# A change to a kernel

A Trainium2 kernel in raw Bass. Each change is traced through the code before it is run; then its result is given, and at the end why.

## The inputs

From the reference program:

~~~python
kernel_name = 'mk_conv_preact_d4_conv_nchw64_r2_196aa5'
~~~

The reference program's inputs, by name, type and shape:

~~~text
x: float32 [4, 32, 64, 64]
L0_conv_W: float32 [1, 1, 9216, 16]
L0_conv_pw: float32 [16, 32, 1, 1]
L0_conv_pb: float32 [16]
L0_conv_cw: float32 [16, 16, 3, 3]
L0_conv_cb: float32 [16]
L1_conv_weights: float32 [32, 32, 9]
L1_conv_tap_offsets: float32 [9, 2]
L2_conv_gk1: float32 [4, 16, 32, 4, 4]
L2_conv_gk2: float32 [4, 1, 16, 1, 1]
L2_conv_w1: float32 [4, 32, 32, 3, 3]
L2_conv_b1: float32 [4, 32]
L2_conv_gamma1: float32 [4, 32]
L2_conv_beta1: float32 [4, 32]
L2_conv_w2: float32 [4, 32, 32, 3, 3]
L2_conv_b2: float32 [4, 32]
L2_conv_gamma2: float32 [4, 32]
L2_conv_beta2: float32 [4, 32]
L3_conv_w1: float32 [10, 32, 32, 3, 3]
L3_conv_w2: float32 [10, 32, 32, 3, 3]
L3_conv_alpha: float32 [10]
L3_conv_bn1_gamma: float32 [32]
L3_conv_bn1_beta: float32 [32]
L3_conv_bn1_mean: float32 [32]
L3_conv_bn1_var: float32 [32]
L3_conv_bn2_gamma: float32 [32]
L3_conv_bn2_beta: float32 [32]
L3_conv_bn2_mean: float32 [32]
L3_conv_bn2_var: float32 [32]
~~~

## The kernel

This version passes the check below. Parts that the changes do not touch are left out, as marked.

~~~python
from contextlib import ExitStack
import concourse.bass as bass
from concourse import mybir
F32 = mybir.dt.float32
F32R = mybir.dt.float32r
I32 = mybir.dt.int32
ALU = mybir.AluOpType
ACT = mybir.ActivationFunctionType
AX = mybir.AxisListType
B, C, H, W = 4, 32, 64, 64
P = B * C
PIX = H * W
# ... lines 13 to 18 stand in the diff
CH = 512
NCH = PIX // CH
CR = CH // W
EPS = 1e-5
NT = H * PW // P
STRIP_T = 5
SL = STRIP_T * P
S0 = SL + 2 * PW
TIT = 2 * STRIP_T
STEPS = NT // TIT
REST = NT - STEPS * TIT
NDMA = 21
# ... lines 31 to 37 stand in the diff
FAR = H + 1
FROWS = 2 * FAR + H + 1
# ... lines 40 to 59 stand in the diff
        cursor = [nc.sbuf_base]
        def sb(name, shape, dt=F32, at=None):
            size = 4
            for n in shape[1:]:
                size *= n
            size = -(-size // 32) * 32
            if at is None:
                at = -(-cursor[0] // 32) * 32
                cursor[0] = at + size
            return nc.alloc_sbuf_tensor_at(name, shape, dt, offset=at), at, at + size
        def sem(name):
            return ctx.enter_context(nc.semaphore(name))
        X = sb("X", [P, PIX])[0]
        U, u_at, _ = sb("U", [P, PIX])
        IMG, img_at, _ = sb("IMG", [P, PH * PW])
        PAR = sb("PAR", [P, NPAR])[0]
        ST = sb("ST", [P, NCH, 6])[0]
        MV = sb("MV", [P, 2])[0]
# ... lines 78 to 84 stand in the diff
        CX = sb("CX", [P, TAPS])[0]
        XG = sb("XG", [P, 1])[0]
        CT = sb("CT", [P, TAPS])[0]
        OFF = sb("OFF", [P, 4, 2 * TAPS])[0]
        OFI = sb("OFI", [P, 2 * TAPS], I32)[0]
        FARN = sb("FARN", [P, 1], I32)[0]
# ... lines 91 to 101 stand in the diff
        HI = sb("HI", [P, PH * PW], F32R)[0]
        LO = sb("LO", [P, PH * PW], F32R)[0]
        P1 = sb("P1", [P, PH * PW])[0]
# ... lines 105 to 108 left out
        WB = sb("WB", [P, 3, CH], F32R)[0]
        WC = sb("WC", [96, CH], F32R)[0]
        PT, pt_at, _ = sb("PT", [P, 4 * CH + 64])
# ... lines 112 to 135 stand in the diff
        Q2 = sb("Q2", [P, 8, NE])[0]
        NA = sb("NA", [P, NE, 3])[0]
        AS = sb("AS", [P, 3])[0]
        OT = [sb(f"OT{i}", [P, CH])[0] for i in range(4)]
# ... lines 140 to 146 left out
        ps = [ctx.enter_context(nc.psum_tensor(f"ps{i}", [P, CH], F32)) for i in range(8)]
        x_in = [sem(f"x_in{i}") for i in range(4)]
        w_pw, w_cw, w_main, w_par, w_l1, w_l2, w_l3 = (sem(f"w_{n}") for n in ("pw", "cw", "main", "par", "l1", "l2", "l3"))
# ... lines 150 to 155 stand in the diff
        var_ready = sem("var_ready")
        rstd_ready = sem("rstd_ready")
        coef_ready = sem("coef_ready")
# ... lines 159 to 176 left out
        x1_done = sem("x1_done")
        image_by_vector = sem("image_by_vector")
        image_by_scalar = sem("image_by_scalar")
        stack_pads_zeroed = sem("stack_pads_zeroed")
        stack1_by_vector = sem("stack1_by_vector")
        stack1_by_scalar = sem("stack1_by_scalar")
        stack1_by_dma = [sem(f"stack1_by_dma{i}") for i in range(2)]
        conv1_done = sem("conv1_done")
        x2_done = sem("x2_done")
        norm2_done = sem("norm2_done")
        masked_conv1_done = sem("masked_conv1_done")
        bn1_ready = sem("bn1_ready")
        masked_conv2_done = sem("masked_conv2_done")
        bn_input_ready = sem("bn_input_ready")
# ... lines 191 to 208 stand in the diff
        z_sum_added = sem("z_sum_added")
        max_sum_done = sem("max_sum_done")
        minus_z_ready = sem("minus_z_ready")
        z_row6_done = sem("z_row6_done")
        conv4_done = sem("conv4_done")
        affine4_done = sem("affine4_done")
        out_rows_done = sem("out_rows_done")
        x3_shifted = sem("x3_shifted")
        out_written = [sem(f"out_written{i}") for i in range(4)]
        stats1_done = sem("stats1_done")
        averaged = sem("averaged")
        block0_in_sbuf = sem("block0_in_sbuf")
# ... lines 221 to 228 left out
        def rows(ap, r, n, c=1, w=W):
            return ap[:, r * PW:(r + n) * PW].rearrange("p (r c) -> p r c", c=PW)[:, :, c:c + w]
        def para_rows(q, h):
            return PARA[:, 16 * q * PW:16 * (q + 1) * PW].rearrange("p (r h c) -> p r h c", h=2, c=PW)[:, :, h, 0:W]
        def pw_bank(k):
# ... lines 234 to 244 stand in the diff
            for i in range(4):
                sp.dma_start(X[:, i * 1024:(i + 1) * 1024], x[:, i * 1024:(i + 1) * 1024]).then_inc(x_in[i], 16)
            sp.dma_start(PAR[:, :], par).then_inc(w_par, 16)
            sp.wait_ge(zeroed, Z_DIAG)
            for b in range(B):
                sp.dma_start(PWB[32 * b:32 * b + 32, :, b, :], pw).then_inc(w_pw, 16)
            for b in range(B):
                lo, up = slice(16 * b, 16 * b + 16), slice(64 + 16 * b, 80 + 16 * b)
                for p, slot, h, dy in ((lo, 0, 0, 0), (up, 0, 0, 1), (up, 0, 1, 0), (lo, 3, 0, 2), (lo, 3, 1, 1), (up, 3, 1, 2)):
                    sp.dma_start(CWB[p, slot:slot + 3, h, b, :], cw[:, dy, :, :]).then_inc(w_cw, 16)
# ... lines 255 to 274 left out
            def repeat_hi(half, n, count):
                m = n + 2 * PW
                sp.wait_ge(strip_hi[half], 16 * 12 * count)
                sp.dma_start(LS[half][0:96, :, 0:m].bitcast(F32), HS[half][0:96, :, 0:m].bitcast(F32)).then_inc(strip_ready[half], 16)
            for half in range(2):
                sp.wait_ge(hi_done, half + 2)
                stack_hi(half, half, SL)
                sp.wait_ge(lo_done, half + 2)
                stack_lo(half, half, SL)
                if half:
                    sp.wait_ge(lo_done, NCH)
# ... lines 286 to 296 stand in the diff
                for half in range(2):
                    s = 2 * it + half
                    sp.wait_ge(tile_done, (2 * it + half - 1) * B * STRIP_T)
# ... lines 300 to 303 left out
            sp.wait_ge(tile_done, (2 * STEPS - 1) * B * STRIP_T)
# ... lines 305 to 308 left out
            def copy_rows(img, groups, r0, r1, ready):
                n = (r1 - r0 - 1) * PW + W
                for b in range(B):
                    for g in range(groups):
                        a = r0 * PW
                        sp.dma_start(SK[32 * g:32 * g + 32, b, a:a + n], img[32 * b:32 * b + 32, a + g:a + g + n]).then_inc(ready, 16)
            sp.wait_ge(zeroed, Z_IMAGE)
            sp.wait_ge(image_by_vector, 2)
            sp.wait_ge(image_by_scalar, 2)
            copy_rows(IMG, 4, 19, 43, stack1_by_dma[0])
# ... lines 319 to 336 stand in the diff
        def _(gp):
            n = [0]
            def step(ins):
                n[0] += 1
                ins.then_inc(pool_step, 1)
                gp.wait_ge(pool_step, n[0])
            gp.memset(PWB[:, :, :, :], 0.0).then_inc(zeroed, 1)
            gp.memset(CWB[:, :, :, :], 0.0).then_inc(zeroed, 1)
            gp.memset(P1[:, :], 0.0).then_inc(zeroed, 1)
            gp.memset(PARA[:, :].rearrange("p (r c) -> p r c", c=PW)[:, :, W:PW], 0.0).then_inc(para_pads, 1)
            def clear_border(m):
                gp.memset(m[:, 0:PW + 1].bitcast(F32), 0.0).then_inc(zeroed, 1)
                gp.memset(m[:, PW + W + 1:(H + 1) * PW + W + 1].bitcast(F32).rearrange("p (r c) -> p r c", c=PW)[:, :, 0:PW - W], 0.0).then_inc(zeroed, 1)
                gp.memset(m[:, (H + 1) * PW + 1:PH * PW].bitcast(F32), 0.0).then_inc(zeroed, 1)
            clear_border(HI)
            clear_border(LO)
            gp.memset(MHALF[:, :], -0.5).then_inc(zeroed, 1)
# ... lines 354 to 361 stand in the diff
                gp.tensor_tensor(RS[:, :], VE[:, :], MHALF[:, 0:1], ALU.pow).then_inc(rstd_ready, 1)
                gp.wait_ge(rstd_ready, k)
            rstd(1)
            for k in range(NCH):
                gp.wait_ge(hi_done, k + 1)
                gp.tensor_tensor(rows(LO, 1 + k * CR, CR), U[:, k * CH:(k + 1) * CH].rearrange("p (r c) -> p r c", c=W),
                                 rows(HI, 1 + k * CR, CR).bitcast(F32), ALU.subtract).then_inc(lo_done, 1)
            step(gp.memset(AVG[:, :, :], 0.0))
            for b in range(B):
                step(gp.affine_select(out=AVG[:, :, :], in_=AVG[:, :, :], compare_op=ALU.not_equal, fill=1.0 / B,
                                      base=-32 * b, pattern=[[0, B], [-1, C]], channel_multiplier=1))
# ... lines 373 to 420 left out
            for y in range(4):
                step(gp.tensor_tensor(WT[:, :, :], W1R[:, :, :], CO[:, y:y + 1, :].broadcast_to([P, C, TAPS]), ALU.mult))
                for k in range(1, TAPS):
# ... lines 424 to 435 stand in the diff
                step(gp.tensor_tensor(sc, sc, MHALF[:, 0:1], ALU.pow))
                step(gp.tensor_tensor(sc, sc, PAR[:, g:g + 1], ALU.mult))
# ... lines 438 to 444 stand in the diff
                gp.memset(sk[:, :, :, 0:1], 0.0).then_inc(stack_pads_zeroed, 1)
                gp.memset(sk[:, :, :, W - last:W], 0.0).then_inc(stack_pads_zeroed, 1)
            gp.wait_ge(tile_done, 132)
            clear_pads(2)
            clear_border(IMG)
            gp.wait_ge(zeroed, Z_IMAGE)
            rstd(2)
            gp.wait_ge(far_known, 1)
# ... lines 453 to 479 stand in the diff
                gp.tensor_tensor(T2[e][:, 0:6 * W], U[:, 0:6 * W], Z[:, e, 0:6 * W], ALU.add)
                gp.tensor_tensor(T2[e][:, 6 * W:7 * W], U[:, (H - 1) * W:PIX], Z[:, e, 7 * W:8 * W], ALU.add).then_inc(first_rows_added, 1)
            xp = X[:, (H - 1 - PROWS) * W:(H - 1) * W].rearrange("p (r c) -> p r c", c=W)[:, :, 1:W - 1]
            for e in range(NE):
# ... lines 484 to 486 left out
                gp.tensor_tensor(xp, xp, RR[e % 2][:, :].rearrange("p (r c) -> p r c", c=W - 2), ALU.add).then_inc(pool_rows_added, 1)
            rstd(4)
        @block.scalar
        def _(act):
# ... lines 491 to 497 left out
            for k in range(NCH):
                act.wait_ge(pw_conv_done, k + 1)
                act.activation(rows(P1[0:64, :], 1 + k * CR, CR), pw_bank(k)[0:64, :].rearrange("p (r c) -> p r c", c=W), ACT.Relu,
                               bias=PAR[0:64, PB:PB + 1]).then_inc(p1_lower_done, 1)
                if k + 2 < NCH:
                    hi(k + 2)
            for q in range(4):
                act.wait_ge(para_conv_done, q + 1)
                act.activation(para_rows(q, 0), ps[4 + q % 2][0:64, :].rearrange("p (r c) -> p r c", c=W), ACT.Identity,
                               bias=PAR[0:64, CB:CB + 1]).then_inc(para_even_done, 1)
            with act.Fori(0, STEPS) as it:
                for pair in range(STRIP_T):
                    act.wait_ge(sums_transposed, it * TIT + 2 * pair + 2)
                    act.activation(P1[:, bass.ds(it * 2 * SL + pair * 2 * P, 2 * P)], pair_bank(pair), ACT.Copy).then_inc(block0_in_sbuf, 1)
            for pair in range(2):
                g = STEPS * TIT + 2 * pair
                n = min(2, NT - g)
                act.wait_ge(sums_transposed, g + n)
                act.activation(P1[:, g * P:(g + n) * P], pair_bank(pair)[:, 0:n * P], ACT.Copy).then_inc(block0_in_sbuf, 1)
# ... lines 517 to 527 stand in the diff
                        ins = norm(SK[32 * g:32 * g + 32, b, (1 + r0) * PW:(1 + r1) * PW].rearrange("p (r c) -> p r c", c=PW)[:, :, col0:col0 + width],
                                   r0, r1, slice(32 * b, 32 * b + 32), pixel0, pixel0 + width)
# ... lines 530 to 552 stand in the diff
                act.activation(Z[:, e, :], ps[e][:, :], ACT.Identity, bias=Q2[:, 6, e:e + 1], scale=Q2[:, 5, e:e + 1]).then_inc(z_done, 1)
            act.wait_ge(minus_z_ready, 1)
            up = U[:, (H - 1 - PROWS) * W:(H - 1) * W].rearrange("p (r c) -> p r c", c=W)[:, :, 1:W - 1]
            for e in range(NE):
                if e >= 2:
                    act.wait_ge(pool_rows_added, e - 1)
                act.activation(RR[e % 2][:, :].rearrange("p (r c) -> p r c", c=W - 2), up, ACT.Relu, bias=Z6[:, e, 1:2]).then_inc(pool_relu_done, 1)
            act.wait_ge(max_sum_done, 1)
            xe = X[:, 6 * W:(H - 1) * W].rearrange("p (r c) -> p r c", c=W)
            act.activation(xe[:, :, 0:1], xe[:, :, 0:1], ACT.Identity, bias=AS[:, 0:1]).then_inc(z_sum_added, 1)
            act.activation(xe[:, :, W - 1:W], xe[:, :, W - 1:W], ACT.Identity, bias=AS[:, 2:3]).then_inc(z_sum_added, 1)
            for i, (r0, r1) in enumerate(PARTS):
# ... lines 565 to 581 stand in the diff
            for k in range(NCH):
                pe.wait_ge(norm0_done, k + 1)
# ... lines 584 to 586 left out
                pe.matmul(pw_bank(k)[:, :], PWB[:, :, :, :], U[:, k * CH:(k + 1) * CH], start=True, stop=True).then_inc(pw_conv_done, 1)
            pe.wait_ge(w_cw, 16 * 6 * B)
            for q in range(4):
                pe.wait_ge(p1_lower_done, min(2 * q + 3, NCH))
# ... lines 591 to 610 left out
            def tile(half, t, b):
                px = lambda s, off, k=P: s[half][0:k, b, off + t * P:off + (t + 1) * P]
                for dy in range(3):
                    pe.matmul(ps[b][:, :], px(HS, dy * PW), WA[:, dy, :], start=(dy == 0), stop=False)
                    pe.matmul(ps[b][:, :], px(LS, dy * PW), WB[:, dy, :], start=False, stop=False)
                pe.matmul(ps[b][:, :], px(TS, 0, 96), WC[:, :], start=False, stop=True).then_inc(tile_done, 1)
# ... lines 617 to 646 left out
            def conv(k, wt, slots, done):
                for y in range(slots):
                    for b in range(B):
                        ins = pe.matmul(ps[k % 4][32 * b:32 * b + 32, :], wt(y), rows(SK[:, b, :], k * CR + y, CR, 0),
                                        start=(y == 0), stop=(y == slots - 1))
                ins.then_inc(done, 1)
            def engine_rows(k, ev, ea):
                if k < 2:
                    pe.wait_ge(ev, k + 1)
                    pe.wait_ge(ea, k + 1)
            pe.wait_ge(far_known, 1)
            far = pe.value_load(FARN[0:1, 0:1], min_val=0, max_val=1)
            with pe.If(far > 0):
                with pe.Fori(0, TAPS) as tap:
                    with pe.Fori(0, NCH) as k:
                        pe.wait_ge(far_window, tap * NCH + k + 1)
# ... lines 663 to 666 left out
            for k in range(NCH):
                engine_rows(k, stack1_by_vector, stack1_by_scalar)
                if k in (2, 5):
                    pe.wait_ge(stack1_by_dma[k // 5], 16 * 16)
# ... lines 671 to 709 stand in the diff
            def step(ins):
                n[0] += 1
                ins.then_inc(vector_step, 1)
                ve.wait_ge(vector_step, n[0])
            def coefs(k):
                step(ve.bn_aggr(MV[:, :], ST[:, :, :]))
                ve.tensor_scalar(VE[:, :], MV[:, 1:2], EPS, None, ALU.add).then_inc(var_ready, 1)
# ... lines 717 to 787 left out
            finish_chunk(NCH - 1)
            ve.wait_ge(stats1_done, NCH)
# ... lines 790 to 799 stand in the diff
                        ins = norm(SK[32 * g:32 * g + 32, b, (1 + r0) * PW:(1 + r1) * PW].rearrange("p (r c) -> p r c", c=PW)[:, :, col0:col0 + width],
                                   r0, r1, slice(32 * b, 32 * b + 32), pixel0, pixel0 + width)
# ... lines 802 to 811 stand in the diff
            ve.wait_ge(image_by_scalar, 3)
            ve.wait_ge(far_known, 1)
            far = ve.value_load(FARN[0:1, 0:1], min_val=0, max_val=1)
            with ve.If(far > 0):
                ve.memset(FE[:, :], 0.0).then_inc(far_image, 1)
                ve.memset(FS[:, :, :], 0.0).then_inc(far_image, 1)
                ve.memset(FB[:, :, :], 0.0).then_inc(far_image, 1)
                ve.wait_ge(far_image, 3)
                norm(rows(FE, FAR + 1, H), 0, H).then_inc(far_image, 1)
                ve.wait_ge(far_image, 4)
                with ve.Fori(0, TAPS) as tap:
                    row0 = ve.value_load(OFI[0:1, bass.ds(tap, 1)], min_val=0, max_val=2 * FAR)
                    col0 = ve.value_load(OFI[0:1, bass.ds(tap + TAPS, 1)], min_val=0, max_val=2 * FAR)
# ... lines 825 to 830 left out
                    with ve.Fori(0, NCH) as k:
# ... lines 832 to 838 left out
                        ve.tensor_tensor(xs, ps[7][:, :], xs, ALU.add).then_inc(far_added, 1)
                        ve.wait_ge(far_added, tap * NCH + k + 1)
                ve.memset(CX[:, :], 0.0).then_inc(far_over, 1)
            for k in range(NCH):
                ve.wait_ge(conv1_done, k + 1)
                xs = X[:, k * CH:(k + 1) * CH]
                ve.tensor_tensor(xs, ps[k % 4][:, :], xs, ALU.add).then_inc(x2_done, 1)
                ve.wait_ge(x2_done, k + 1)
                ins = ve.bn_stats(ST[:, k, :], xs)
# ... lines 848 to 862 stand in the diff
            ve.tensor_scalar(Q2[:, 7, 0:1], M2[:, 0, 1:2], EPS, None, ALU.add).then_inc(bn_input_ready, 1)
            step(ve.tensor_tensor(M2[:, 1, 0:1], M2[:, 0, 0:1], PAR[:, B1:B1 + 1], ALU.add))
            step(ve.tensor_tensor(M2[:, 1, 1:2], PAR[:, B1:B1 + 1], M2[:, 1, 0:1], ALU.subtract))
            ve.wait_ge(bn_power_done, 1)
            step(ve.tensor_tensor(Q2[:, 7, 2:3], Q2[:, 7, 1:2], PAR[:, G1:G1 + 1], ALU.mult))
# ... lines 868 to 884 stand in the diff
            step(ins)
            for i in (0, 2, 3, 5):
# ... lines 887 to 891 left out
            ve.tensor_copy(Q2[:, 0, :], M2[:, :, 0]).then_inc(bn_input_ready, 1)
# ... lines 893 to 941 left out
            ve.wait_ge(pool_rows_added, NE)
            for k in range(3, NCH):
# ... lines 944 to 962 stand in the diff
    from concourse.bass_utils import run_bass_kernel_spmd as run
    g = {k: np.asarray(v) for k, v in inputs.items()}
# ... lines 965 to 986 stand in the diff
    ins, args = {}, []
    for name, a in arrays.items():
# ... lines 989 to 994 left out
~~~

## The check

Each version is built for the chip and then run in the instruction-level simulator with its race detector on. The run must end, and the outputs must be finite and agree with the reference within bounds. A version can fail by a data race, a semaphore race, a deadlock, NaN or inf, wrong values, a read of memory that it has not written, or a refusal by the build. The simulator fills memory that was never written with NaN and refuses most reads of bytes that still belong to an earlier tile.

## Change 1, to the kernel above

~~~diff
--- before.py
+++ after.py
@@ -13,6 +13,7 @@
 E0 = 16
 NE = 4
 NM = 10
+MS = 3
 TAPS = 9
 PW = W + 2
 PH = 68
@@ -31,7 +32,10 @@
 CROWS = 8
 PROWS = 22
 REP = H - CROWS + 1
-QI = CROWS + 2
+HR = CROWS + 2
+CP_ROWS = 7
+QR = 16
+QROWS = QR + 2
 NIMG = PH * PW
 NPIX = B * PIX
 WIN = 3
@@ -40,20 +44,19 @@
 FCOLS = 2 * FAR + PW + 1
 Z_DIAG = 2
 Z_BORDER = Z_DIAG + 1 + 2 * 3 + 1
-Z_WEIGHT = Z_BORDER + 4
+Z_WEIGHT = Z_BORDER
 Z_IMAGE = Z_WEIGHT + 3
-Z_LATER = Z_IMAGE + 2
-Z_HIDDEN = Z_LATER + NE + 4
+Z_LATER = Z_IMAGE + 3
 SHARE4_V = [(b, g) for b in range(B) for g in range(4)][:10]
 SHARE4_A = [(b, g) for b in range(B) for g in range(4)][10:]
-SHARE3_V = [(b, g) for b in range(B) for g in range(3)][:8]
-SHARE3_A = [(b, g) for b in range(B) for g in range(3)][8:]
+IMG_V = 40
 PARTS = ((6, 24), (24, H - 1 - PROWS))
 def span(g):
     return max(g - 1, 0), max(1 - g, 0), W - abs(g - 1)
 PB, CB, B1, G1, BE1, B2, G2, BE2 = 0, 1, 2, 3, 4, 5, 9, 13
-N1G, N1B, N1M, N1V, N2G, N2B, N2M, N2V, AL, DY, DX = 17, 18, 19, 20, 21, 22, 23, 24, 25, 35, 44
-NPAR = 53
+N1G, N1B, N1M, N1V, N2G, N2B, N2M, N2V, AL, DY, DX = 17, 18, 19, 20, 21, 22, 23, 24, 25, 28, 37
+N1GR, N1VR = 46, 78
+NPAR = 110
 def build(nc, x, w0, pw, cw, w1, w2a, w2b, w3a, w3b, par, out):
     ctx = ExitStack()
     with ctx:
@@ -78,7 +81,7 @@
         VE = sb("VE", [P, 1])[0]
         RS = sb("RS", [P, 1])[0]
         NMR = sb("NMR", [P, 1])[0]
-        MHALF = sb("MHALF", [P, 4])[0]
+        MHALF = sb("MHALF", [P, C])[0]
         WE = sb("WE", [P, 4, C])[0]
         W1R = sb("W1R", [P, C, TAPS])[0]
         CO = sb("CO", [P, 4, TAPS])[0]
@@ -91,11 +94,9 @@
         FC = sb("FC", [P, 4, TAPS])[0]
         INS = sb("INS", [P, 2])[0]
         WT = sb("WT", [P, C, TAPS])[0]
-        W2A = sb("W2A", [P, 3, NE * C])[0]
-        W2B = sb("W2B", [P, NE, 3, C])[0]
-        W3A = sb("W3A", [P, 3 * C])[0]
-        W3B = sb("W3B", [P, 3 * C])[0]
+        SROW = sb("SROW", [P, C])[0]
         AVG = sb("AVG", [P, B, C])[0]
+        MIX = sb("MIX", [P, MS, B, C])[0]
         ID = sb("ID", [P, P])[0]
         S3 = sb("S3", [P, 8])[0]
         top = cursor[0]
@@ -112,24 +113,27 @@
         RA = sb("RA", [P, 3, CH], at=pt_at)[0]
         PWB = sb("PWB", [P, 2, B, E0])[0]
         CWB = sb("CWB", [P, 6, 2, B, E0])[0]
-        PARA, _, para_end = sb("PARA", [B * E0, H * PW])
+        PARA, para_at, _ = sb("PARA", [B * E0, H * PW])
+        WR3, _, wr3_end = sb("WR3", [P, MS, TAPS, C], at=para_at)
+        WR3B = sb("WR3B", [P, MS, TAPS, C], at=wr3_end)[0]
         PROD = [sb(f"PROD{i}", [P, CH])[0] for i in range(2)]
         RED = [sb(f"RED{i}", [P, P])[0] for i in range(2)]
-        WR3 = sb("WR3", [96, NM, 3 * C], at=para_end - NM * 3 * C * 4)[0]
-        WR3B = sb("WR3B", [96, NM, 3 * C], at=para_end - 2 * NM * 3 * C * 4)[0]
         assert cursor[0] <= nc.sbuf_usable_end, (cursor[0], nc.sbuf_usable_end)
         hi_end = cursor[0]
         cursor[0] = top
+        W2A = sb("W2A", [P, TAPS, NE * C])[0]
+        W2B = sb("W2B", [P, TAPS, C])[0]
+        W3A = sb("W3A", [P, TAPS, C])[0]
+        W3B = sb("W3B", [P, TAPS, C])[0]
         SKF, _, skf_end = sb("SK", [P, B * NIMG])
         SK = SKF[:, :].rearrange("p (b n) -> p b n", b=B)
-        SH = SKF[:, 0:NE * B * QI * W].rearrange("p (e b n) -> p e b n", e=NE, b=B)
-        H1 = sb("H1", [P, B, CROWS * W])[0]
-        CS = sb("CS", [P, B, 7 * W])[0]
+        HP = sb("HP", [P, B, HR * PW])[0]
+        CP = sb("CP", [P, CP_ROWS * PW])[0]
+        HQ = sb("HQ", [P, B, QROWS * PW])[0]
         Z = sb("Z", [P, NE, CH])[0]
         Z6 = sb("Z6", [P, NE, W])[0]
         T2 = [sb(f"T2{i}", [P, CH])[0] for i in range(4)]
         RR = [sb(f"RR{i}", [P, PROWS * (W - 2)])[0] for i in range(2)]
-        IMG2 = sb("IMG2", [P, PH * PW])[0]
         S1 = sb("S1", [P, 5, 6])[0]
         S2 = sb("S2", [P, NE, 3, 6])[0]
         M2 = sb("M2", [P, NE, 2])[0]
@@ -150,6 +154,9 @@
         zeroed = sem("zeroed")
         w0_split = sem("w0_split")
         w1_mixed = sem("w1_mixed")
+        mix_ready = sem("mix_ready")
+        w3_summed = sem("w3_summed")
+        w3_in_sbuf = sem("w3_in_sbuf")
         w3_mixed = sem("w3_mixed")
         pool_step = sem("pool_step")
         vector_step = sem("vector_step")
@@ -191,18 +198,14 @@
         bn_power_done = sem("bn_power_done")
         bn2_ready = sem("bn2_ready")
         z_done = sem("z_done")
-        stack3_by_vector = sem("stack3_by_vector")
-        stack3_by_scalar = sem("stack3_by_scalar")
-        stack3_by_dma = [sem(f"stack3_by_dma{i}") for i in range(2)]
         conv3_done = sem("conv3_done")
-        hidden3_done = sem("hidden3_done")
-        stack4_by_dma = [sem(f"stack4_by_dma{i}") for i in range(3)]
+        hidden3_by_vector = sem("hidden3_by_vector")
+        hidden3_by_scalar = sem("hidden3_by_scalar")
+        halo_by_vector = sem("halo_by_vector")
+        halo_by_scalar = sem("halo_by_scalar")
         compact_by_vector = sem("compact_by_vector")
-        compact_by_scalar = sem("compact_by_scalar")
         hidden_by_vector = sem("hidden_by_vector")
         hidden_by_scalar = sem("hidden_by_scalar")
-        hidden_stack_by_vector = sem("hidden_stack_by_vector")
-        hidden_stack_by_scalar = sem("hidden_stack_by_scalar")
         first_rows_added = sem("first_rows_added")
         pool_relu_done = sem("pool_relu_done")
         pool_rows_added = sem("pool_rows_added")
@@ -234,11 +237,12 @@
             return ps[(6, 7, 0, 1)[k % 4]]
         def pair_bank(pair):
             return ps[4 + pair % 4][:, 0:2 * P]
-        def hidden_copy(e, g):
-            pixel0, col0, width = span(g)
-            src = H1[32 * e:32 * e + 32, :, :].rearrange("p b (r c) -> p b r c", c=W)[:, :, :, pixel0:pixel0 + width]
-            dst = SH[32 * g:32 * g + 32, e, :, W:(1 + CROWS) * W].rearrange("p b (r c) -> p b r c", c=W)[:, :, :, col0:col0 + width]
-            return dst, src
+        def hidden_rows(b, r, n):
+            return HP[:, b, r * PW:(r + n) * PW].rearrange("p (r c) -> p r c", c=PW)[:, :, 1:1 + W]
+        def quarter_rows(q, b0, b1, r, n):
+            return HQ[32 * q:32 * q + 32, b0:b1, r * PW:(r + n) * PW].rearrange("p b (r c) -> p b r c", c=PW)[:, :, :, 1:1 + W]
+        def half_rows(b, h):
+            return HQ[:, b, (1 + h * CR) * PW:(1 + (h + 1) * CR) * PW].rearrange("p (r c) -> p r c", c=PW)[:, :, 1:1 + W]
         block = ctx.enter_context(nc.Block())
         @block.sync
         def _(sp):
@@ -286,11 +290,9 @@
                     sp.wait_ge(pw_conv_done, NCH)
                 stack_third(half, half, SL)
                 repeat_hi(half, SL, 1)
-            sp.dma_start(W2A[0:96, :, :], w2a).then_inc(w_l2, 16)
-            sp.dma_start(W2B[0:96, :, :, :], w2b).then_inc(w_l2, 16)
             sp.wait_ge(pt_done, 5)
-            sp.dma_start(WR3[:, :, :], w3a).then_inc(w_l3, 16)
-            sp.dma_start(WR3B[:, :, :], w3b).then_inc(w_l3, 16)
+            sp.dma_start(WR3[:, :, :, :], w3a).then_inc(w_l3, 16)
+            sp.dma_start(WR3B[:, :, :, :], w3b).then_inc(w_l3, 16)
             for g in range(4):
                 sp.dma_start(W1R[32 * g:32 * g + 32, :, :], w1).then_inc(w_l1, 16)
             with sp.Fori(1, STEPS) as it:
@@ -319,18 +321,12 @@
             sp.wait_ge(image_by_vector, 3)
             sp.wait_ge(image_by_scalar, 3)
             copy_rows(IMG, 4, 43, 67, stack1_by_dma[1])
-            sp.wait_ge(image_by_vector, 5)
-            sp.wait_ge(image_by_scalar, 5)
-            copy_rows(IMG, 3, 18, 42, stack3_by_dma[0])
-            sp.wait_ge(image_by_vector, 6)
-            sp.wait_ge(image_by_scalar, 6)
-            copy_rows(IMG, 3, 42, 66, stack3_by_dma[1])
-            for i, (r0, r1, k) in enumerate(((0, 18, 3), (18, 42, 6), (42, 66, 8))):
-                sp.wait_ge(hidden3_done, k)
-                copy_rows(IMG2, 3, r0, r1, stack4_by_dma[i])
-            for k in range(NCH):
-                sp.wait_ge(out_rows_done, k + 1)
-                sp.dma_start(out[:, k * CH:(k + 1) * CH], OT[k % 4][:, :]).then_inc(out_written[k % 4], 16)
+            sp.dma_start(W2A[:, :, :], w2a).then_inc(w_l2, 16)
+            sp.dma_start(W2B[:, :, :], w2b).then_inc(w_l2, 16)
+            for n in range(NCH):
+                k = 2 * (n % 4) + 1 - n // 4
+                sp.wait_ge(out_rows_done, n + 1)
+                sp.dma_start(out[:, k * CH:(k + 1) * CH], OT[n % 4][:, :]).then_inc(out_written[n % 4], 16)
             for i in range(4):
                 sp.wait_ge(out_written[i], 16 * NCH // 4)
         @block.gpsimd
@@ -354,8 +350,6 @@
             step(gp.memset(ID[:, :], 0.0))
             step(gp.affine_select(out=ID[:, :], in_=ID[:, :], compare_op=ALU.not_equal, fill=1.0, base=0,
                                   pattern=[[-1, P]], channel_multiplier=1))
-            for w in (W2A[96:128, :, :], W2B[96:128, :, :, :], W3A[96:128, :], W3B[96:128, :]):
-                gp.memset(w, 0.0).then_inc(zeroed, 1)
             gp.wait_ge(zeroed, Z_WEIGHT)
             def rstd(k):
                 gp.wait_ge(var_ready, k)
@@ -424,12 +418,11 @@
                     ins = gp.tensor_tensor(WT[:, :, 0] if k < TAPS - 1 else WE[:, y, :], WT[:, :, 0], WT[:, :, k], ALU.add)
                     step(ins)
             gp.memset(CT[:, :], 0.0).then_inc(w1_mixed, 1)
-            gp.wait_ge(w_l3, 32)
-            for raw, eff in ((WR3, W3A[0:96, :]), (WR3B, W3B[0:96, :])):
-                step(gp.tensor_scalar(eff, raw[:, 0, :], PAR[0:96, AL:AL + 1], None, ALU.mult))
-                for e in range(1, NM):
-                    step(gp.tensor_scalar(raw[:, e, :], raw[:, e, :], PAR[0:96, AL + e:AL + e + 1], None, ALU.mult))
-                    step(gp.tensor_tensor(eff, eff, raw[:, e, :], ALU.add))
+            for m in range(MS):
+                step(gp.tensor_scalar(MIX[:, m, :, :], AVG[:, :, :], PAR[:, AL + m:AL + m + 1], float(B), ALU.mult, ALU.mult))
+            step(gp.tensor_scalar(SROW[:, :], PAR[:, N1VR:N1VR + C], 1.0, EPS, ALU.mult, ALU.add))
+            step(gp.tensor_tensor(SROW[:, :], SROW[:, :], MHALF[:, :], ALU.pow))
+            step(gp.tensor_tensor(SROW[:, :], SROW[:, :], PAR[:, N1GR:N1GR + C], ALU.mult))
             for i, (g, be, m, v) in enumerate(((N1G, N1B, N1M, N1V), (N2G, N2B, N2M, N2V))):
                 sc, sh = S3[:, 2 * i:2 * i + 1], S3[:, 2 * i + 1:2 * i + 2]
                 step(gp.tensor_scalar(sc, PAR[:, v:v + 1], 1.0, EPS, ALU.mult, ALU.add))
@@ -438,7 +431,7 @@
                 step(gp.tensor_tensor(sh, PAR[:, m:m + 1], sc, ALU.mult))
                 step(gp.tensor_tensor(sh, PAR[:, be:be + 1], sh, ALU.subtract))
             step(gp.tensor_scalar(S3[:, 4:5], S3[:, 3:4], -1.0, None, ALU.mult))
-            gp.memset(CT[:, :], 0.0).then_inc(w3_mixed, 1)
+            gp.memset(CT[:, :], 0.0).then_inc(mix_ready, 1)
             def clear_pads(last):
                 gp.memset(SK[:, :, 0:PW], 0.0).then_inc(stack_pads_zeroed, 1)
                 sk = SK[:, :, PW:19 * PW].rearrange("p b (r c) -> p b r c", c=PW)
@@ -453,27 +446,16 @@
             far = gp.value_load(FARN[0:1, 0:1], min_val=0, max_val=1)
             with gp.If(far > 0):
                 gp.wait_ge(far_over, 1)
-            for m in (CS[:, :, :], IMG2[:, :]):
+            for m in (CP[:, :], HP[:, :, :], HQ[:, :, :]):
                 gp.memset(m, 0.0).then_inc(zeroed, 1)
-            gp.wait_ge(conv1_done, NCH)
-            for e in range(NE):
-                gp.memset(SH[:, e, :, 0:W], 0.0).then_inc(zeroed, 1)
             rstd(3)
-            sh = SH[:, :, :, :].rearrange("p e b (r c) -> p (e b) r c", c=W)
-            gp.memset(SH[96:128, :, :, :], 0.0).then_inc(zeroed, 1)
-            gp.wait_ge(zeroed, Z_HIDDEN - 3)
-            gp.memset(sh[0:96, :, QI - 1, :], 0.0).then_inc(zeroed, 1)
-            gp.wait_ge(zeroed, Z_HIDDEN - 2)
-            gp.memset(sh[0:96, :, :, 0], 0.0).then_inc(zeroed, 1)
-            gp.wait_ge(zeroed, Z_HIDDEN - 1)
-            gp.memset(sh[0:96, :, :, W - 1], 0.0).then_inc(zeroed, 1)
-            gp.wait_ge(zeroed, Z_HIDDEN)
             gp.wait_ge(bn_input_ready, 1)
             gp.tensor_tensor(Q2[:, 7, 1:2], Q2[:, 7, 0:1], MHALF[:, 0:1], ALU.pow).then_inc(bn_power_done, 1)
             gp.wait_ge(bn_input_ready, 4)
-            gp.tensor_tensor(Q2[:, 4, :], Q2[:, 3, :], MHALF[:, :], ALU.pow).then_inc(bn_power_done, 1)
-            gp.wait_ge(masked_conv2_done, NE)
-            clear_pads(1)
+            gp.tensor_tensor(Q2[:, 4, :], Q2[:, 3, :], MHALF[:, 0:NE], ALU.pow).then_inc(bn_power_done, 1)
+            gp.wait_ge(w3_in_sbuf, 2)
+            gp.tensor_tensor(W3A[:, :, :], W3A[:, :, :], SROW[:, :].rearrange("p (a o) -> p a o", a=1).broadcast_to([P, TAPS, C]),
+                             ALU.mult).then_inc(w3_mixed, 1)
             gp.wait_ge(norm2_done, 1)
             for e in range(NE):
                 gp.wait_ge(z_done, e + 1)
@@ -517,11 +499,11 @@
             def norm(out_ap, k0, k1, p=slice(0, P), c0=0, c1=W):
                 return act.activation(out_ap, X[p, k0 * W:k1 * W].rearrange("p (r c) -> p r c", c=W)[:, :, c0:c1], ACT.Identity,
                                       bias=NMR[p, 0:1], scale=RS[p, 0:1])
-            def image_and_stack(base, groups, first_rows, share, own):
+            def image_and_stack(base, first_rows, share, own):
                 act.wait_ge(coef_ready, base)
                 for k in (3, 5):
                     norm(rows(IMG, 1 + k * CR, CR), k * CR, (k + 1) * CR).then_inc(image_by_scalar, 1)
-                act.wait_ge(stack_pads_zeroed, 3 if groups == 4 else 6)
+                act.wait_ge(stack_pads_zeroed, 3)
                 for n, (r0, r1) in enumerate(((0, first_rows), (first_rows, first_rows + CR))):
                     for b, g in share:
                         pixel0, col0, width = span(g)
@@ -530,23 +512,17 @@
                     ins.then_inc(own, 1)
                     if n == 0:
                         norm(rows(IMG, 1 + 7 * CR, CR), 7 * CR, 8 * CR).then_inc(image_by_scalar, 1)
-            image_and_stack(1, 4, CR + 2, SHARE4_A, stack1_by_scalar)
+            image_and_stack(1, CR + 2, SHARE4_A, stack1_by_scalar)
             act.wait_ge(coef_ready, 2)
             act.wait_ge(zeroed, Z_LATER)
-            for b, g in SHARE3_A:
-                pixel0, col0, width = span(g)
-                ins = norm(CS[32 * g:32 * g + 32, b, W:5 * W].rearrange("p (r c) -> p r c", c=W)[:, :, col0:col0 + width],
-                           0, 4, slice(32 * b, 32 * b + 32), pixel0, pixel0 + width)
-            ins.then_inc(compact_by_scalar, 1)
             act.activation(U[:, :], X[:, :], ACT.Identity, bias=NMR[:, 0:1], scale=RS[:, 0:1]).then_inc(norm2_done, 1)
+            act.wait_ge(w3_summed, 1)
+            for i, w in enumerate((W3A, W3B)):
+                act.activation(w[:, :, :], ps[5 + i][:, 0:TAPS * C].rearrange("p (t o) -> p t o", o=C), ACT.Copy).then_inc(w3_in_sbuf, 1)
             act.wait_ge(bn1_ready, 1)
             for b in (1, 3):
-                act.activation(H1[:, b, 0:5 * W], ps[b][:, 0:5 * W], ACT.Relu, bias=Q2[:, 7, 3:4], scale=Q2[:, 7, 2:3]).then_inc(hidden_by_scalar, 1)
-            act.wait_ge(hidden_by_vector, 3)
-            act.wait_ge(hidden_by_scalar, 2)
-            act.wait_ge(zeroed, Z_HIDDEN)
-            for e in range(NE):
-                act.activation(*hidden_copy(e, 0), ACT.Copy).then_inc(hidden_stack_by_scalar, 1)
+                act.activation(hidden_rows(b, 1, 5), ps[b][:, 0:5 * W].rearrange("p (r c) -> p r c", c=W), ACT.Relu, bias=Q2[:, 7, 3:4],
+                               scale=Q2[:, 7, 2:3]).then_inc(hidden_by_scalar, 1)
             act.wait_ge(bn2_ready, 1)
             for e in range(NE):
                 act.wait_ge(z_row6_done, e + 1)
@@ -565,17 +541,23 @@
                 act.wait_ge(max_sum_done, i + 1)
                 xh = X[:, r0 * W:r1 * W].rearrange("p (r c) -> p r c", c=W)[:, :, 1:W - 1]
                 act.activation(xh, xh, ACT.Identity, bias=AS[:, 1:2]).then_inc(z_sum_added, 1)
-            image_and_stack(3, 3, CR + 1, SHARE3_A, stack3_by_scalar)
+            act.wait_ge(coef_ready, 3)
+            norm(rows(IMG, 1 + IMG_V, H - IMG_V), IMG_V, H).then_inc(image_by_scalar, 1)
             act.wait_ge(w3_mixed, 1)
-            act.wait_ge(zeroed, Z_LATER)
-            for k in range(NCH):
-                act.wait_ge(conv3_done, k + 1)
-                act.activation(rows(IMG2, 1 + k * CR, CR), ps[k % 4][:, :].rearrange("p (r c) -> p r c", c=W), ACT.Relu,
-                               bias=S3[:, 1:2], scale=S3[:, 0:1]).then_inc(hidden3_done, 1)
-            act.wait_ge(image_by_vector, 7)
-            act.wait_ge(stack3_by_vector, 2)
-            act.wait_ge(stack3_by_scalar, 2)
+            act.wait_ge(image_by_vector, 4)
+            act.wait_ge(image_by_scalar, 4)
             act.activation(X[:, :], X[:, :], ACT.Identity, bias=S3[:, 3:4]).then_inc(x3_shifted, 1)
+            for h in range(2):
+                act.wait_ge(conv3_done, h + 1)
+                for b in range(2):
+                    act.activation(half_rows(b, h), ps[4 * h + b][:, :].rearrange("p (r c) -> p r c", c=W), ACT.Relu,
+                                   bias=S3[:, 1:2]).then_inc(hidden3_by_scalar, 1)
+                act.wait_ge(hidden3_by_scalar, 2 * h + 2)
+                for q in range(3):
+                    if h == 0:
+                        act.activation(quarter_rows(q, 0, 2, QR + 1, 1), quarter_rows(q + 1, 0, 2, 1, 1), ACT.Copy).then_inc(halo_by_scalar, 1)
+                    else:
+                        act.activation(quarter_rows(q + 1, 0, 2, 0, 1), quarter_rows(q, 0, 2, QR, 1), ACT.Copy).then_inc(halo_by_scalar, 1)
         @block.tensor
         def _(pe):
             pe.wait_ge(w_pw, 64)
@@ -671,39 +653,55 @@
                 if k >= 4:
                     pe.wait_ge(x2_done, k - 3)
                 conv(k, lambda y: WE[:, y, :], 4, conv1_done)
+            pe.wait_ge(mix_ready, 1)
+            pe.wait_ge(w_l3, 32)
+            for i, w in enumerate((WR3, WR3B)):
+                for m in range(MS):
+                    ins = pe.matmul(ps[5 + i][:, 0:TAPS * C], MIX[:, m, :, :], w[:, m, :, :], start=(m == 0), stop=(m == MS - 1))
+            ins.then_inc(w3_summed, 1)
             pe.wait_ge(w_l2, 32)
             pe.wait_ge(compact_by_vector, 1)
-            pe.wait_ge(compact_by_scalar, 1)
-            for b in range(B):
-                for dy in range(3):
-                    ins = pe.matmul(ps[b][:, 0:5 * W], W2A[:, dy, :], CS[:, b, dy * W:(dy + 5) * W], start=(dy == 0), stop=(dy == 2))
-                ins.then_inc(masked_conv1_done, 1)
-            for e in range(NE):
-                pe.wait_ge(hidden_stack_by_vector, 2 * e + 2)
-                pe.wait_ge(hidden_stack_by_scalar, e + 1)
-                for dy in range(3):
+            for t in range(TAPS):
+                for b in range(B):
+                    p = slice(32 * b, 32 * b + 32)
+                    ins = pe.matmul(ps[b][:, 0:5 * W], W2A[p, t, :], rows(CP[p, :], t // 3, 5, t % 3), start=(t == 0), stop=(t == TAPS - 1))
+            ins.then_inc(masked_conv1_done, 1)
+            pe.wait_ge(hidden_by_vector, 3)
+            pe.wait_ge(hidden_by_scalar, 2)
+            for t in range(TAPS):
+                for e in range(NE):
+                    p = slice(32 * e, 32 * e + 32)
                     for b in range(B):
-                        ins = pe.matmul(ps[e][32 * b:32 * b + 32, :], W2B[:, e, dy, :], SH[:, e, b, dy * W:(dy + CROWS) * W],
-                                        start=(dy == 0), stop=(dy == 2))
-                ins.then_inc(masked_conv2_done, 1)
+                        ins = pe.matmul(ps[e][32 * b:32 * b + 32, :], W2B[p, t, :], rows(HP[p, b, :], t // 3, CROWS, t % 3),
+                                        start=(t == 0), stop=(t == TAPS - 1))
+            ins.then_inc(masked_conv2_done, 1)
             for i, q in ((0, 0), (1, 2)):
                 pe.wait_ge(bn_input_ready, 2 + i)
                 pe.matmul(ps[4][:, 8 * i:8 * i + NE], AVG[:, :, :], Q2[:, q, :], start=True, stop=True).then_inc(averaged, 1)
             pe.wait_ge(w3_mixed, 1)
-            for k in range(NCH):
-                engine_rows(k, stack3_by_vector, stack3_by_scalar)
-                if k in (2, 5):
-                    pe.wait_ge(stack3_by_dma[k // 5], 16 * 12)
-                if k >= 4:
-                    pe.wait_ge(hidden3_done, k - 3)
-                conv(k, lambda y: W3A[:, 32 * y:32 * y + 32], 3, conv3_done)
-            for k in range(NCH):
-                if k in (0, 2, 5):
-                    pe.wait_ge(stack4_by_dma[(k + 1) // 3], 16 * 12)
-                pe.wait_ge(hidden3_done, min(5 + k, NCH))
-                if k >= 4:
-                    pe.wait_ge(affine4_done, k - 3)
-                conv(k, lambda y: W3B[:, 32 * y:32 * y + 32], 3, conv4_done)
+            pe.wait_ge(image_by_vector, 4)
+            pe.wait_ge(image_by_scalar, 4)
+            for h in range(2):
+                for t in range(TAPS):
+                    for b in range(B):
+                        p = slice(32 * b, 32 * b + 32)
+                        for q in range(4):
+                            ins = pe.matmul(ps[4 * h + b][32 * q:32 * q + 32, :], W3A[p, t, :], rows(IMG[p, :], QR * q + CR * h + t // 3, CR, t % 3),
+                                            start=(t == 0), stop=(t == TAPS - 1))
+                ins.then_inc(conv3_done, 1)
+            pe.wait_ge(hidden3_by_vector, 4)
+            pe.wait_ge(hidden3_by_scalar, 4)
+            for n in range(2):
+                h = 1 - n
+                pe.wait_ge(halo_by_vector, 3 * n + 3)
+                pe.wait_ge(halo_by_scalar, 3 * n + 3)
+                for t in range(TAPS):
+                    for q in range(4):
+                        p = slice(32 * q, 32 * q + 32)
+                        for b in range(B):
+                            ins = pe.matmul(ps[4 * n + q][32 * b:32 * b + 32, :], W3B[p, t, :], rows(HQ[p, b, :], CR * h + t // 3, CR, t % 3),
+                                            start=(t == 0), stop=(t == TAPS - 1))
+                ins.then_inc(conv4_done, 1)
         @block.vector
         def _(ve):
             n = [0]
@@ -790,10 +788,10 @@
             def norm(out_ap, k0, k1, p=slice(0, P), c0=0, c1=W):
                 return ve.tensor_scalar(out_ap, X[p, k0 * W:k1 * W].rearrange("p (r c) -> p r c", c=W)[:, :, c0:c1],
                                         MV[p, 0:1], RS[p, 0:1], ALU.subtract, ALU.mult)
-            def image_and_stack(groups, first_rows, share, own, whole):
+            def image_and_stack(first_rows, share, own):
                 for k in (2, 4):
                     norm(rows(IMG, 1 + k * CR, CR), k * CR, (k + 1) * CR).then_inc(image_by_vector, 1)
-                ve.wait_ge(stack_pads_zeroed, 3 if groups == 4 else 6)
+                ve.wait_ge(stack_pads_zeroed, 3)
                 for n, (r0, r1) in enumerate(((0, first_rows), (first_rows, first_rows + CR))):
                     for b, g in share:
                         pixel0, col0, width = span(g)
@@ -802,10 +800,8 @@
                     ins.then_inc(own, 1)
                     if n == 0:
                         norm(rows(IMG, 1 + 6 * CR, CR), 6 * CR, 7 * CR).then_inc(image_by_vector, 1)
-                if whole:
-                    norm(rows(IMG, 1, 2 * CR), 0, 2 * CR).then_inc(image_by_vector, 1)
             coefs(2)
-            image_and_stack(4, CR + 2, SHARE4_V, stack1_by_vector, False)
+            image_and_stack(CR + 2, SHARE4_V, stack1_by_vector)
             ve.wait_ge(stack1_by_vector, 2)
             ve.wait_ge(stack1_by_scalar, 2)
             ve.wait_ge(image_by_vector, 3)
@@ -848,15 +844,11 @@
             step(ins)
             coefs(3)
             ve.wait_ge(zeroed, Z_LATER)
-            for b, g in SHARE3_V:
-                pixel0, col0, width = span(g)
-                ins = norm(CS[32 * g:32 * g + 32, b, W:5 * W].rearrange("p (r c) -> p r c", c=W)[:, :, col0:col0 + width],
-                           0, 4, slice(32 * b, 32 * b + 32), pixel0, pixel0 + width)
-            ins.then_inc(compact_by_vector, 1)
+            norm(rows(CP, 1, 4), 0, 4).then_inc(compact_by_vector, 1)
             step(ve.memset(S1[:, 4, :], 0.0))
             step(ve.memset(S1[:, 4, 0:6:3], (NPIX - B * 5 * W) / 2.0))
+            ve.wait_ge(masked_conv1_done, 1)
             for b in range(B):
-                ve.wait_ge(masked_conv1_done, b + 1)
                 ins = ve.bn_stats(S1[:, b, :], ps[b][:, 0:5 * W])
             step(ins)
             step(ve.bn_aggr(M2[:, 0, :], S1[:, :, :]))
@@ -868,17 +860,13 @@
             ve.scalar_tensor_tensor(Q2[:, 7, 3:4], M2[:, 1, 1:2], Q2[:, 7, 2:3], PAR[:, BE1:BE1 + 1], ALU.mult, ALU.add).then_inc(bn1_ready, 1)
             ve.wait_ge(bn1_ready, 1)
             for b in (0, 2):
-                step(ve.tensor_scalar(H1[:, b, 0:5 * W], ps[b][:, 0:5 * W], Q2[:, 7, 2:3], Q2[:, 7, 3:4], ALU.mult, ALU.add))
-                ve.tensor_scalar(H1[:, b, 0:5 * W], H1[:, b, 0:5 * W], 0.0, None, ALU.max).then_inc(hidden_by_vector, 1)
-            ve.tensor_scalar(H1[:, :, 5 * W:CROWS * W], Q2[:, 7, 3:4].rearrange("p (a c) -> p a c", a=1).broadcast_to([P, B, 3 * W]), 0.0, None, ALU.max).then_inc(hidden_by_vector, 1)
-            ve.wait_ge(hidden_by_vector, 3)
-            ve.wait_ge(hidden_by_scalar, 2)
-            ve.wait_ge(zeroed, Z_HIDDEN)
+                step(ve.tensor_scalar(hidden_rows(b, 1, 5), ps[b][:, 0:5 * W].rearrange("p (r c) -> p r c", c=W), Q2[:, 7, 2:3], Q2[:, 7, 3:4],
+                                      ALU.mult, ALU.add))
+                ve.tensor_scalar(hidden_rows(b, 1, 5), hidden_rows(b, 1, 5), 0.0, None, ALU.max).then_inc(hidden_by_vector, 1)
+            ve.tensor_scalar(HP[:, :, 6 * PW:9 * PW].rearrange("p b (r c) -> p b r c", c=PW)[:, :, :, 1:1 + W],
+                             Q2[:, 7, 3:4].rearrange("p (a b c) -> p a b c", a=1, b=1).broadcast_to([P, B, 3, W]), 0.0, None, ALU.max).then_inc(hidden_by_vector, 1)
+            ve.wait_ge(masked_conv2_done, 1)
             for e in range(NE):
-                for g in (1, 2):
-                    ve.tensor_copy(*hidden_copy(e, g)).then_inc(hidden_stack_by_vector, 1)
-            for e in range(NE):
-                ve.wait_ge(masked_conv2_done, e + 1)
                 ve.bn_stats(S2[:, e, 0, :], ps[e][:, 0:6 * W])
                 ve.bn_stats(S2[:, e, 1, :], ps[e][:, 6 * W:7 * W])
                 ins = ve.bn_stats(S2[:, e, 2, :], ps[e][:, 7 * W:8 * W])
@@ -944,19 +932,31 @@
                 ins = ve.bn_stats(ST[:, k, :], X[:, k * CH:(k + 1) * CH])
             step(ins)
             coefs(4)
-            image_and_stack(3, CR + 1, SHARE3_V, stack3_by_vector, True)
-            ve.wait_ge(image_by_vector, 7)
-            ve.wait_ge(image_by_scalar, 6)
-            for k in range(NCH):
-                ve.wait_ge(conv4_done, k + 1)
-                ve.scalar_tensor_tensor(T2[k % 4][:, :].rearrange("p (r c) -> p r c", c=W), ps[k % 4][:, :].rearrange("p (r c) -> p r c", c=W),
+            norm(rows(IMG, 1, IMG_V), 0, IMG_V).then_inc(image_by_vector, 1)
+            ve.wait_ge(w3_mixed, 1)
+            for h in range(2):
+                ve.wait_ge(conv3_done, h + 1)
+                for b in range(2, 4):
+                    ve.tensor_scalar(half_rows(b, h), ps[4 * h + b][:, :].rearrange("p (r c) -> p r c", c=W), S3[:, 1:2], 0.0,
+                                     ALU.add, ALU.max).then_inc(hidden3_by_vector, 1)
+                ve.wait_ge(hidden3_by_vector, 2 * h + 2)
+                for q in range(3):
+                    if h == 0:
+                        ve.tensor_copy(quarter_rows(q, 2, 4, QR + 1, 1), quarter_rows(q + 1, 2, 4, 1, 1)).then_inc(halo_by_vector, 1)
+                    else:
+                        ve.tensor_copy(quarter_rows(q + 1, 2, 4, 0, 1), quarter_rows(q, 2, 4, QR, 1)).then_inc(halo_by_vector, 1)
+            ve.wait_ge(image_by_vector, 4)
+            ve.wait_ge(image_by_scalar, 4)
+            ve.wait_ge(x3_shifted, 1)
+            for n in range(NCH):
+                k = 2 * (n % 4) + 1 - n // 4
+                ve.wait_ge(conv4_done, n // 4 + 1)
+                ve.scalar_tensor_tensor(T2[n % 4][:, :].rearrange("p (r c) -> p r c", c=W), ps[n][:, :].rearrange("p (r c) -> p r c", c=W),
                                         S3[:, 2:3], rows(IMG, 1 + k * CR, CR), ALU.mult, ALU.add).then_inc(affine4_done, 1)
-                ve.wait_ge(affine4_done, k + 1)
-                if k == 0:
-                    ve.wait_ge(x3_shifted, 1)
-                if k >= 4:
-                    ve.wait_ge(out_written[k % 4], 16 * (k // 4))
-                ve.scalar_tensor_tensor(OT[k % 4][:, :], T2[k % 4][:, :], S3[:, 4:5], X[:, k * CH:(k + 1) * CH], ALU.max, ALU.add).then_inc(out_rows_done, 1)
+                ve.wait_ge(affine4_done, n + 1)
+                if n >= 4:
+                    ve.wait_ge(out_written[n % 4], 16 * (n // 4))
+                ve.scalar_tensor_tensor(OT[n % 4][:, :], T2[n % 4][:, :], S3[:, 4:5], X[:, k * CH:(k + 1) * CH], ALU.max, ALU.add).then_inc(out_rows_done, 1)
 def kernel(**inputs):
     import numpy as np
     import concourse.bacc as bacc
@@ -965,22 +965,25 @@
     col = lambda a: np.tile(a, P // a.size).reshape(P, 1)
     row = lambda a: np.broadcast_to(a.reshape(1, -1), (P, a.size))
     eo = lambda a: np.tile(a.T, (B, 1))
+    slots = lambda a: np.concatenate([a, np.zeros((4 * MS - NM,) + a.shape[1:], a.dtype)]).reshape((MS, 4) + a.shape[1:])
     par = np.concatenate(
         [col(g['L0_conv_pb']), col(g['L0_conv_cb'])]
         + [g['L2_conv_' + n].reshape(P, 1) for n in ('b1', 'gamma1', 'beta1')]
         + [eo(g['L2_conv_' + n]) for n in ('b2', 'gamma2', 'beta2')]
         + [col(g['L3_conv_bn%d_%s' % (i, n)]) for i in (1, 2) for n in ('gamma', 'beta', 'mean', 'var')]
-        + [row(g['L3_conv_alpha']), row(g['L1_conv_tap_offsets'][:, 0]), row(g['L1_conv_tap_offsets'][:, 1])], axis=1)
+        + [np.repeat(slots(g['L3_conv_alpha']).T, C, axis=0), row(g['L1_conv_tap_offsets'][:, 0]), row(g['L1_conv_tap_offsets'][:, 1])]
+        + [row(g['L3_conv_bn1_' + n]) for n in ('gamma', 'var')], axis=1)
+    four = lambda a: np.tile(a, (B,) + (1,) * (a.ndim - 1))
     arrays = {
         'x': g['x'].reshape(P, PIX),
         'w0': g['L0_conv_W'].reshape(C, C, TAPS, E0).transpose(2, 1, 0, 3).reshape(TAPS, C, C * E0),
         'pw': np.broadcast_to(g['L0_conv_pw'].reshape(E0, C).T[:, None, :], (C, 2, E0)),
         'cw': g['L0_conv_cw'].transpose(1, 2, 3, 0),
         'w1': g['L1_conv_weights'].transpose(1, 0, 2),
-        'w2a': g['L2_conv_w1'].transpose(4, 2, 3, 0, 1).reshape(96, 3, NE * C),
-        'w2b': g['L2_conv_w2'].transpose(4, 2, 0, 3, 1).reshape(96, NE, 3, C),
-        'w3a': g['L3_conv_w1'].transpose(4, 2, 0, 3, 1).reshape(96, NM, 3 * C),
-        'w3b': g['L3_conv_w2'].transpose(4, 2, 0, 3, 1).reshape(96, NM, 3 * C),
+        'w2a': four(g['L2_conv_w1'].transpose(2, 3, 4, 0, 1).reshape(C, TAPS, NE * C)),
+        'w2b': g['L2_conv_w2'].transpose(0, 2, 3, 4, 1).reshape(P, TAPS, C),
+        'w3a': slots(g['L3_conv_w1']).transpose(1, 3, 0, 4, 5, 2).reshape(P, MS, TAPS, C),
+        'w3b': slots(g['L3_conv_w2']).transpose(1, 3, 0, 4, 5, 2).reshape(P, MS, TAPS, C),
         'par': par,
     }
     nc = bacc.Bacc("TRN2", target_bir_lowering=False, num_devices=1)
~~~

### Trace

1. Hunks in order.
- Constants: MS, HR, QR, CP_ROWS, IMG_V are new. Z_WEIGHT, Z_IMAGE and Z_LATER are recounted, Z_HIDDEN goes, and the PAR columns move.
- Allocation: MHALF widens and SROW and MIX are added. W2A/W2B/W3A/W3B move from below `top` to its start, so SK shifts. WR3/WR3B sit at the start of PARA. HP, CP, HQ replace SH, H1, CS, IMG2.
- Semaphores: mix_ready, w3_summed, w3_in_sbuf, hidden3_by_*, halo_by_* are new; the stack3/stack4 ones go.
- Sync: w2a/w2b load late, and output chunks are reordered.
- Pool: MIX, SROW, three memsets, W3A scaled in place.
- Scalar, tensor, vector: nine-tap convs with K=32 on banks 0-7, w3 summed on banks 5 and 6, halo copies.
- Host: new layouts.

2. Zero counts. PWB, CWB, P1 give 3, two `clear_border` calls give 6, MHALF 1: total 10 = Z_BORDER = Z_WEIGHT. IMG borders bring 13 = Z_IMAGE; CP, HP, HQ bring 16 = Z_LATER. Closed.

3. PAR. AL=25 takes 3 columns, DY=28 and DX=37 take 9 each, N1GR=46 and N1VR=78 take 32 each, ending at 110. `np.repeat(slots(...).T, C, axis=0)` gives [128,3]. AVG is 1/B where p%32 equals c, so MIX is alpha[4m+p//32] on that diagonal. `slots(w1).transpose(1,3,0,4,5,2)` is (slot, in, m, ky, kx, out). The sum over m=0..2 gives the mixed weight in every quadrant. Closed.

4. w3 chain. Pool increments mix_ready; PE runs six matmuls, 288 columns each, within a bank; ACT waits `w3_summed, 1` and copies; Pool waits `w3_in_sbuf, 2`, scales W3A by SROW and increments w3_mixed. Pool's rstd(3) is issued before that wait, so ACT's `coef_ready, 2` can arrive. No cycle.

5. Layer 2. CP has 7 rows; PE reads t//3+5 ≤ 7 rows and columns t%3+64 ≤ 66. HP has 10 rows: 1-5 from PSUM, 6-8 constant, 0 and 9 zero; reads end at row 10. Row tile b writes bank b in conv1 and row tile e writes bank e in conv2. The Trainium skill's PSUM page says unsynchronised writes from different row tiles of one tiling mode into one bank × quadrant collide; here each has its own bank. PE waits hidden_by_vector 3 and hidden_by_scalar 2 before overwriting. Closed.

6. Layer 3. Conv3 half h, batch b goes to bank 4h+b, quarter q to quadrant q. Image waits reach 4 on both sides: 2, 3, then 4. Conv4 n=0 uses h=1, reading HQ rows 8-17; row 17 is copied at h==0. n=1 uses h=0 and row 0, copied at h==1, and halo waits are 3 and 6. Banks 0-7 are free after hidden3 reaches 4 and 4. Output n=0 gives k=1, n=3 gives 7, n=4 gives 0, n=7 gives 6, matching bank n=4(1-h)+q. X is shifted only after both image waits. Closed.

7. WR3 lifetime. It now lives until PE reads it after conv1. WR3+WR3B take 6912 of PARA's 16896 bytes. The second layout from `top` is W 8064, SK to 79872, HP to 90432, CP to 92288, HQ to 111296, Z to 119488, Z6 to 120512, T2 to 128704, RR to 139648. Z, T2 and RR are written after w3_in_sbuf. HS, LS, TS and WA are left out, so para_at is not exact; no overlap with HQ is shown.

8. W2A over HI. The sync DMA follows image_by_vector 3, which lies behind all strip loads by way of tile_done. Closed.

9. What does SK's shift of 8064 bytes do to early pad writes? HI, LO and P1 stand at top+0, 17952 and 35904, each 17952 bytes. SK's batch stride is 4488·4 = 17952 too. Before the change, SK batch 2 started exactly on P1. `clear_pads(2)` touched rows 0-18 of it, flat P1 elements 0-1253, which are chunks 0-2 of block 0.
After the change batch 2 starts at 8064+35904 = 43968, P1 element (43968-35904)/4 = 2016, row 30 column 36. Row 0 of the pad clear covers elements 2016-2081. Row 18's column 0 is element 2016+18·66 = 3204, row 48 column 36, and its columns 62-63 are 3266-3267, row 49 columns 32-33. These are real pixels of chunks 3 to 6.

10. What orders those writes? Pool has `gp.wait_ge(tile_done, 132)` and then `clear_pads(2)`; 132 = 33·4 is the end of PE's tile matmuls. P1 holds block 0's output: `act.activation(P1[:, bass.ds(it * 2 * SL + pair * 2 * P, 2 * P)], pair_bank(pair), ACT.Copy)`, with the rest written at 3840 and up. tile_done says PE finished; it says nothing of ACT's last copies or of the last reads of P1. Element 3204 lies in tile 25, and chunk 6 ends at element 3696 in tile 28, in the last loop trip. Its reader needs the pair holding tiles 28 and 29, after their transposes.

11. Can tile_done 132 imply that read by bank reuse? Each ps[b] is reused per tile, so tile 32 implies consumption of earlier sums. That easily covers chunks 0-2, needed before the change. It covers chunk 6 only if its P1 read is issued before the last sums are consumed. `finish_chunk(NCH - 1)` stands after the tiles, so the tail chunks finish late. The exact reader lines (717-787) are left out, so this stays probable and not proven.

12. Remaining places. SK batches 0 and 1 fall within HI and LO, whose strips are finished; batch 3 starts at 61920 in the strip area, also spent. The new memsets of CP, HP, HQ start at 79872, beyond P1. The far branch is partly left out and not weighed.

13. Weighing. Counts, weights, banks and halos close. The one exposed access is Pool's `gp.memset(sk[:, :, :, 0:1], 0.0)` on P1 rows 30-49 with only tile_done 132 before it, where previously it met only rows 0-18. Forecast: an unordered write against the late reads of P1, reported as a data race; a pass remains possible should the hidden chunk loop read chunk 6 early enough.

Verdict before the run: it fails with a data race (chance of passing: 45 in 100).

### Result

The version failed with a data race.

~~~text
RaceCondition: Single-core race (core 0)
WRITE(SK_103) without proper synchronization with prior op READ(P1_78) which is DVE instruction #310, but this WRITE is only synchronized with DVE instructions through #308.
Prior Instruction I-4281 : DVE TensorTensor wait:S[block0_in_sbuf]>=15 out=[dt.float32@X_49_set+3072:[[4096, 128], [1, 512]]] in=[dt.float32@P1_78_set+3168:[[4488, 128], [66, 8], [1, 64]], dt.float32@X_49_set+3072:[[4096, 128], [1, 512]]] op=AluOpType.add  update:S[x1_done]++1
Current Instruction I-1044 :  PL Memset out=[dt.float32@SK_103_set+66:[[17952, 128], [4488, 4], [66, 18]]] mode=Const constant=0  update:S[stack_pads_zeroed]++1
~~~

## Trying a fix

Steps 9 to 11 found this: the memset at `SK_103` +66 meets DVE #310, chunk 6's read at `P1_78` +3168, while Pool is ordered only through #308. Pool needs the chunk loop's end; `stats1_done` NCH, which `ve` itself awaits, likely follows every P1 read and covers all three pad memsets.

~~~diff
--- before.py
+++ after.py
@@ -439,4 +439,5 @@
                 gp.memset(sk[:, :, :, W - last:W], 0.0).then_inc(stack_pads_zeroed, 1)
             gp.wait_ge(tile_done, 132)
+            gp.wait_ge(stats1_done, NCH)
             clear_pads(2)
             clear_border(IMG)
~~~

Statistics of a chunk need its finished X, so the last count should follow all eight adds from P1. The vector engine reaches that count before `coefs(2)` and before its own wait for `stack_pads_zeroed`, so no cycle is expected. No semaphore total or address changes. The remaining risk is a later fault in layers 2 and 3 that this race hid, or a left-out order of the statistics; a pass is likely. Chance of passing: 84 in 100.

The patched version passed the check.

The run confirms that waiting for all eight counts of `stats1_done` orders the pad memsets, though not on a chip. That this count follows every P1 read was a guess at left-out lines. The patch cures the fault; it gives up overlap with the last chunks, even chunk 7, which no pad touches. Still to check: the far branch clears FE, at a left-out address, while WR3 stays unread until after conv1.

## Why change 1 failed

The deciding rule is from the Trainium skill's overview: engines run independently, and unsynchronised access to the same memory is a real hazard. A count from PE orders Pool after vector only as far as PE itself had waited for vector, directly or through another engine. Before the change the pads met only chunks 0-2, likely covered by left-out bank-reuse waits. A chip could add zeros in place of block 0 values; that timing was not run.

The trace in hindsight. The forecast was right. Steps 9 and 10 decided it: element 3204, chunk 6, and a wait on PE only. The message settles step 11's open doubt, since the wait reaches only #308, and the patched version passes with a wait on `stats1_done`.

Step 12 is false: "SK batches 0 and 1 fall within HI and LO". Batch 1 spans bytes 26016 to 43968, while LO ends at 35904, so it runs 8064 bytes into P1, though its pad rows stay in LO.

Step 13 is false in giving the quoted column memset "P1 rows 30-49": it writes elements 2082 to 3204, rows 31-48. Row 30 comes from the row-0 memset and row 49 from columns 62-63. Its "The one exposed access" is false too: the memset of columns 62-63 writes elements 3200-3201 and 3266-3267, also read as chunk 6, behind the same wait.

Steps 7, 11 and 12 rested partly on left-out lines.

To carry over. When an allocation is inserted before an aliased buffer, recompute which old elements each early write now hits, and check that its wait covers the last access to those elements, directly or through a chain of other engines' waits.
